# A change to a kernel

A Trainium2 kernel in raw Bass. Each change is traced through the code before it is run; then its result is given, and at the end why.

## The inputs

From the reference program:

~~~python
kernel_name = 'mk_macaron_d1_jaxref_r8_1a96ea'
~~~

The reference program's inputs, by name, type and shape:

~~~text
L0_attn_x: float32 [2, 1024, 128]
L0_attn_W_dkv: float32 [128, 32]
L0_attn_W_uk: float32 [32, 512]
L0_attn_W_uv: float32 [32, 512]
L0_attn_W_dq: float32 [128, 64]
L0_attn_W_uq: float32 [64, 512]
L0_attn_W_qr: float32 [64, 256]
L0_attn_W_kr: float32 [128, 32]
L0_attn_W_out: float32 [512, 128]
L0_attn_idx_wq: float32 [128, 256]
L0_attn_idx_wk: float32 [128, 64]
L0_attn_idx_w: float32 [4]
L0_attn_raw_delta: float32 [16]
L0_ffn_w_qkv: float32 [128, 384]
L0_ffn_w_o: float32 [128, 128]
L0_ffn_g1: float32 [128]
L0_ffn_b1: float32 [128]
L0_ffn_wg: float32 [128, 8]
L0_ffn_w1: float32 [8, 128, 512]
L0_ffn_bb1: float32 [8, 512]
L0_ffn_w2: float32 [8, 512, 128]
L0_ffn_bb2: float32 [8, 128]
L0_ffn_g2: float32 [128]
L0_ffn_b2: float32 [128]
~~~

## The kernel

This version passes the check below. Parts that the changes do not touch are left out, as marked.

~~~python
from contextlib import ExitStack
import numpy as np
import concourse.bass as bass
from concourse import mybir
F32 = mybir.dt.float32
BF16 = mybir.dt.bfloat16
U32 = mybir.dt.uint32
ALU = mybir.AluOpType
ACT = mybir.ActivationFunctionType
AX_X = mybir.AxisListType.X
P = 128
B, L, D = 2, 1024, 128
TOK = B * L
NT = TOK // P
TB = L // P
BANK = 512
NG = TOK // BANK
H, HD = 16, 8
PAIRS = B * H // 2
# ... lines 20 to 29 left out
NH, DH, DC, DCQ, DR = 8, 64, 32, 64, 32
NIH = 4
LW, KTS = 64, 96
NSEL = KTS - LW
HALF = DR // 2
BT = 16
NB = L // BT
GB = BT // 4
LP = L + P - BT
ROWKV = DC + 2 * DR
# ... lines 40 to 49 left out
def constants():
# ... lines 51 to 58 left out
    theta = (1.0 / f(10000.0) ** (f(2.0) * np.arange(HALF, dtype=f) / f(DR))).astype(f).astype(np.float64)
    a_sel = (LW + np.arange(P) % NSEL)[:, None] * theta[None, :]
    sign = np.where(np.arange(P) % DR < HALF, -1.0, 1.0)[:, None]
    c = {"ident": np.eye(P),
         "mask_qk": np.where(k > q, NEG, 0.0),
         "mask_kq": np.where(q > k, NEG, 0.0),
         "iota8": np.broadcast_to(np.arange(E), (P, E)),
         "nonlocal": np.where(k <= q, 3e38, -3e38),
         "keep": np.where(override, 0.0, 1.0),
         "fill": np.where(override, np.broadcast_to(sel, (P, NSEL)), 0.0),
         "mask_early": np.where(np.concatenate([np.broadcast_to(early, (P, P)), own], 1), 0.0, NEG),
         "mask_main": np.where(np.concatenate([main, own], 1), 0.0, NEG),
# ... lines 71 to 76 stand in the diff
    theta = (1.0 / np.float32(10000.0) ** (np.float32(2.0) * np.arange(HALF, dtype=np.float32) / np.float32(DR))).astype(np.float32)
    th = np.tile(theta.astype(np.float64), P // HALF)[:, None]
    t = np.arange(L)
    sign = np.where(np.arange(P) % DR < HALF, -1.0, 1.0)[:, None]
    tabs = []
    for pos in (t, np.where(t < LW, t, 2 * t - (LW - 1))):
        a = pos[None, :] * th
        tabs += [np.cos(a), sign * np.sin(a)]
    return np.ascontiguousarray(np.stack(tabs, 1).astype(np.float32))
# ... lines 86 to 91 left out
def build(nc, ins, const_ap, rot_ap, out):
    at, width = const_layout()
    ffn = {n[7:]: a for n, a in ins.items() if n.startswith("L0_ffn_")}
    attn = {n[8:]: a for n, a in ins.items() if n.startswith("L0_attn_")}
# ... lines 96 to 98 left out
    with ExitStack() as ctx:
        def sb(name, shape, dt=F32):
            return ctx.enter_context(nc.sbuf_tensor(name, shape, dt))
        def sem(name):
            return ctx.enter_context(nc.semaphore(name))
        bank = [ctx.enter_context(nc.psum_tensor(f"bank{i}", [P, BANK], F32)) for i in range(8)]
        const = sb("const", [P, width])
        def cst(name):
            o, n = at[name]
            return const[:, o:o + n]
# ... lines 109 to 123 left out
        w_qkv = sb("w_qkv", [P, 3 * D])
        w_o = sb("w_o", [P, D])
        wg = sb("wg", [P, E])
        gains = sb("gains", [P, 4, D])
        bb1 = sb("bb1", [P, E, FC])
        bb2 = sb("bb2", [E, D])
        bias1 = [sb(f"bias1_{i}", [P, FC]) for i in range(2)]
        WKV = sb("WKV", [P, 2 * DR + DC])
# ... lines 132 to 140 stand in the diff
        WOUT = sb("WOUT", [P, NH // 2, D])
        idx_w = sb("idx_w", [P, NIH])
        delta_col = sb("delta_col", [P, 6])
        delta_row = sb("delta_row", [P, 6, DR])
        rot_sel = sb("rot_sel", [P, 2 * DR])
        arena = sb("arena", [P, ARENA // 4])
        views = {}
        def view(part, shape, dt=F32, rows=P):
            n = int(np.prod(shape)) * (2 if dt == BF16 else 4) // 4
            off = views.get(part, 0)
            views[part] = off + n
            assert off + n <= ARENA // 4, (part, off + n)
            v = arena[0:rows, off:off + n]
            v = v if dt == F32 else v.bitcast(dt)
            if len(shape) == 1:
                return v
            names = "abcd"[:len(shape)]
            sizes = {x: m for x, m in zip(names, shape)}
            return v.rearrange(f"p ({' '.join(names)}) -> p {' '.join(names)}", **sizes)
# ... lines 160 to 166 left out
        VA = view("ffn", (PAIRS, 2, TB, STRIP))
# ... lines 168 to 178 left out
        QALL = view("sel", (NH, TOK), rows=96)
        OA = QALL[0:DC]
        RAW = QALL.rearrange("p h t -> p (h t)")
        KL = view("sel", (B, LP), rows=96)
        KVS = view("sel", (NT, ROWKV))
# ... lines 184 to 186 left out
        PRD = view("sel", (GB, 2 * DR))
        SM = [view("sel", (2 * P,)) for i in range(2)]
        PB = [view("sel", (2 * P,)) for i in range(2)]
        PTS = [view("sel", (2 * P,)) for i in range(2)]
        VW = [view("sel", (DC,)) for i in range(4)]
        IDX = view("sel", (NT * P // 4,)).bitcast(U32)
        col = view("sel", (2, 4))
        SC = view("sel", (L,))
        RL = [view("sel", (L,)) for i in range(2)]
        best = view("sel", (4, 8))
        bidx = view("sel", (4, 8)).bitcast(U32)
        bidf = view("sel", (2, NSEL))
# ... lines 199 to 210 stand in the diff
        idx8 = sb("idx8", [P, NT, 8], U32)
        idxf = sb("idxf", [P, NT, 2])
        g16 = sb("g16", [P, 4, NT])
# ... lines 214 to 218 left out
        x_loaded, const_loaded, w_loaded, sel_w_loaded = (sem(n) for n in ("x_loaded", "const_loaded", "w_loaded", "sel_w_loaded"))
        setup_done, filled = sem("setup_done"), sem("filled")
        var_ready, rstd_ready = sem("var_ready"), sem("rstd_ready")
        xn_ready, h_ready = sem("xn_ready"), sem("h_ready")
        turned, xt_ready = sem("turned"), sem("xt_ready")
        qk_done, p1_done, r1_done, p2_done, p3_done = (sem(n) for n in ("qk_done", "p1_done", "r1_done", "p2_done", "p3_done"))
        v_done, va_ready = sem("v_done"), sem("va_ready")
        rows_spilled = [sem(f"rows_spilled{b}") for b in range(B)]
        rows_loaded = [sem(f"rows_loaded{i}") for i in range(RING)]
        s1_done, max_done, mb_ready, mt_done, maxrow_ready = (sem(n) for n in ("s1_done", "max_done", "mb_ready", "mt_done", "maxrow_ready"))
        st_done, exp_done, pv_done, ot_ready, o_turned, att_done = (sem(n) for n in ("st_done", "exp_done", "pv_done", "ot_ready", "o_turned", "att_done"))
        o_done, r_done, gate_done, lg_ready, eg_ready, w8_ready = (sem(n) for n in ("o_done", "r_done", "gate_done", "lg_ready", "eg_ready", "w8_ready"))
        w8_turned, wt_ready, b2_done, acc0_ready = (sem(n) for n in ("w8_turned", "wt_ready", "b2_done", "acc0_ready"))
        a_done, gelu_done, y_done, acc_done = (sem(n) for n in ("a_done", "gelu_done", "y_done", "acc_done"))
        ew_loaded = [sem(f"ew_loaded{i}") for i in range(2)]
        x_ready = sem("x_ready")
        stored = sem("stored")
        raw_loaded, uqk_turned, uqk_ready, prep_done, prep_ready = (sem(n) for n in ("raw_loaded", "uqk_turned", "uqk_ready", "prep_done", "prep_ready"))
        delta_loaded, sig_ready, ang_ready, trig_ready, rot_sel_ready = (sem(n) for n in ("delta_loaded", "sig_ready", "ang_ready", "trig_ready", "rot_sel_ready"))
        qi_done, qi_ready, ki_done, ki_ready = (sem(n) for n in ("qi_done", "qi_ready", "ki_done", "ki_ready"))
# ... lines 239 to 252 stand in the diff
        block = ctx.enter_context(nc.Block())
        w1_d, w2_d = ffn["w1"], ffn["w2"].rearrange("e (c p) d -> e p c d", p=P)
        def sp_rows(sp, c, it, buf):
# ... lines 256 to 258 left out
            for s in range(2):
                for dst, src, axis in ((QB, q_rows, 1), (KB, k_rows, 0)):
                    rows = src[it:it + 1, s] if isinstance(it, int) else src[bass.ds(it, 1), s]
                    rows = rows.rearrange("a d r t -> r (a d) t").unsqueeze(axis).broadcast_to([3, 3, HD, L])
                    for i in range(3):
                        sp.dma_start(dst[buf][s][i * 3 * HD:(i + 1) * 3 * HD, :], rows[i]).then_inc(rows_loaded[buf], 16)
# ... lines 265 to 274 left out
        def sp_ffn(sp, c):
            if c:
                sp.wait_ge(x_ready, 2)
            sp_expert(sp, c, 0, 0)
            sp_expert(sp, c, 1, 1)
            for b in range(B):
                sp.wait_ge(p3_done, 8 * c + 8 // B * (b + 1))
                for src, dst in ((qparts, q_rows), (kparts, k_rows)):
                    sp.dma_start(dst[b * (PAIRS // B):(b + 1) * (PAIRS // B)].rearrange("j s d r t -> (j s d) r t"),
                                 src[:, :, b * L:(b + 1) * L]).then_inc(rows_spilled[b], 16)
# ... lines 285 to 296 left out
        def sp_sel(sp):
            sp.wait_ge(x_ready, 1)
            for dst, src in ((RAW[0:DCQ, 0:NH * DH], attn["W_uq"]), (RAW[0:DC, NH * DH:2 * NH * DH], attn["W_uk"]),
                             (RAW[0:DC, 2 * NH * DH:3 * NH * DH], attn["W_uv"])):
                sp.dma_start(dst, src).then_inc(raw_loaded, 16)
            sp.wait_ge(kv_ready, 4)
            for b in range(B):
                base = b * LP
                sp.dma_start(kv_rows[base + LW:base + LW + L].rearrange("(t p) n -> p t n", p=P),
                             KVS[:, b * TB:(b + 1) * TB, :]).then_inc(kv_stored, 16)
                sp.dma_start(kv_rows[base:base + LW], KVS[0:LW, b * TB, :]).then_inc(kv_stored, 16)
                tail = LP - LW - L
                sp.dma_start(kv_rows[base + LW + L:base + LP], KVS[0:tail, b * TB, :]).then_inc(kv_stored, 16)
            sp.wait_ge(relu_done, NT * NIH)
            sp.wait_ge(si_done, NT * NIH)
            sp.dma_start(ROT, rot_ap).then_inc(rot_loaded, 16)
            for n in range(2 * B):
                g, b = n // B, n % B
# ... lines 315 to 330 stand in the diff
            pool.memset(VA[:, :, :, :, HD:HD + 1], 1.0)
            pool.memset(MB[:, :, :], 0.0)
            for buf in range(RING):
                for s in range(2):
                    pool.drain()
                    pool.memset(QB[buf][s][64:MAXROW, :], 0.0)
                    pool.memset(KB[buf][s][64:MAXROW, :], 0.0)
                    pool.drain()
                    pool.memset(KB[buf][s][MAXROW:MAXROW + MAXROWS, :], 1.0)
            pool.drain()
            pool.memset(spare[:, 3:4], float(c)).then_inc(filled, 1)
        def pool_sel(pool):
            pool_rstd(pool, 3)
            pool.wait_ge(kv_stored, 16 * 3 * B)
            with pool.Fori(0, NT // 2) as i:
                for half in range(2):
                    pool.wait_ge(idx_ready, 8 * i + 4 * (half + 1))
                    pool.tensor_copy(IB[half][:, :], IDX[:, bass.ds((2 * i + half) * (P // 4), P // 4)]).then_inc(staged, 1)
                    pool.drain()
                    for k in range(P // BT):
                        pool.wait_ge(ob_done, C0 + i * (2 * P // BT) + half * (P // BT) + k - 3)
# ... lines 352 to 435 left out
        def pe_ffn(pe, c):
# ... lines 437 to 464 left out
            for gq in range(NG):
                pe.wait_ge(xt_ready, NG * (n_turn + 1) + gq + 1)
# ... lines 467 to 480 left out
            for gq in range(NG):
                pe.wait_ge(wt_ready, NG * c + gq + 1)
# ... lines 483 to 499 left out
        def pe_expert(pe, c, e, buf, visit):
            pe.wait_ge(ew_loaded[buf], 32 * (E // 2 * c + 1 + visit))
            for tb in range(NG + 1):
# ... lines 503 to 508 left out
                if tb >= 1:
# ... lines 510 to 513 left out
                    for t in range(4):
                        for f in range(FC):
                            m = pe.matmul(bank[4 + k][:, t * P:(t + 1) * P], H1[k][:, f, t * P:(t + 1) * P],
                                          W2[buf][:, f, :], start=(f == 0), stop=(f == FC - 1))
# ... lines 518 to 524 stand in the diff
            for k in range(2):
                for j in range(NH // 2):
                    o = (k + 1) * NH * DH + j * P
                    m = pe.transpose(bank[5][:, (4 * k + j) * DC:(4 * k + j + 1) * DC], RAW[0:DC, o:o + P], ident[0:DC, 0:DC])
            m.then_inc(uqk_turned, 1)
            pe.wait_ge(uqk_ready, 3)
            for h in range(NH):
                r, j = slice((h % 2) * DH, (h % 2 + 1) * DH), h // 2
# ... lines 533 to 541 stand in the diff
                          start=True, stop=True).then_inc(qi_done, 1)
            for n in range(4):
                pe.wait_ge(qi_ready, n + 1)
                pe.matmul(bank[n][:, :], WIK[:, :], XT[:, n * BANK:(n + 1) * BANK], start=True, stop=True).then_inc(ki_done, 1)
            for q in range(4):
                pe.wait_ge(qi_ready, 5 + q)
                for t in range(4):
                    m = pe.matmul(bank[4 + q][:, t * P:t * P + ROWKV], XT[:, (4 * q + t) * P:(4 * q + t + 1) * P], WKV[:, :],
# ... lines 550 to 554 left out
            for tile in range(NT):
                b, w = tile // TB, (tile % TB) * P + LW
                for h in range(NIH):
# ... lines 558 to 561 left out
                    for half in range((w + BANK - 1) // BANK):
                        lo, hi = half * BANK, min(w, (half + 1) * BANK)
                        m = pe.matmul(bank[2 * (u % 3) + half][:, 0:hi - lo], QI[r, h // 2, tile * P:(tile + 1) * P],
                                      KI[r, b * L + lo:b * L + hi], start=True, stop=True)
# ... lines 566 to 569 left out
            pe.wait_ge(relu_done, NT * NIH)
            pe.wait_ge(idx_ready, 4 * NT)
            for n in range(4):
                pe.matmul(bank[n][0:DCQ, :], WDQ[:, :], XT[:, n * BANK:(n + 1) * BANK], start=True, stop=True).then_inc(cq_done, 1)
            for n in range(4):
# ... lines 575 to 603 stand in the diff
                pe.wait_ge(idx_ready, 4 * tile)
            pe.transpose(bank[6][0:NSEL, 0:P], bidf[:, tile % 2, :], ident).then_inc(i_turned, 1)
        def run_blocks(eng, ahead, block_):
            with eng.Fori(0, B) as b:
                ahead(eng, b, b * NB, 0)
                for k in range(4):
                    block_(eng, b, b * NB + k, k, True, ahead)
                with eng.Fori(1, NB // 4 - 1) as i:
                    for k in range(4):
                        block_(eng, b, b * NB + i * 4 + k, k, False, ahead)
                for k in range(4):
                    block_(eng, b, b * NB + (NB - 4) + k, k, False, ahead if k < 3 else None)
# ... lines 616 to 619 left out
        def pe_local(pe, b, n, k):
            pe.wait_ge(qs_ready, n + 1)
            pe.wait_ge(sm_ready, C0 + n - 1)
            keys = KL.rearrange("p b t -> p (b t)")
            pe.matmul(bank[k % 2][:, 0:P], QS[k % 2], keys[:, bass.ds(n * BT + b * (LP - L), P)], start=True, stop=True)
        def pe_gt(pe, n, k):
            pe.wait_ge(rot_done, n + 1)
            pe.wait_ge(gts_ready, C0 + n - 1)
# ... lines 628 to 630 left out
        def pe_sel_scores(pe, n, k):
            pe.wait_ge(gts_ready, C0 + n + 1)
# ... lines 633 to 636 left out
        def pe_block(pe, b, n, k, early, ahead):
# ... lines 638 to 642 left out
            pe.wait_ge(pts_ready, C0 + n - 1)
# ... lines 644 to 649 left out
            pe.wait_ge(oa_ready, C0 + n - 1)
            pe.wait_ge(pts_ready, C0 + n + 1)
# ... lines 652 to 659 left out
        def act_turn(act, n):
            for g in range(NG):
                act.wait_ge(turned, NG * n + g + 1)
                act.activation(XT[:, g * BANK:(g + 1) * BANK], bank[g][:, :], ACT.Copy).then_inc(xt_ready, 1)
# ... lines 664 to 675 left out
        def act_maxrows(act, c, it, buf):
            act.wait_ge(mt_done, PAIRS * c + it + 1)
            for s in range(2):
                act.activation(QB[buf][s][MAXROW:MAXROW + MAXROWS, :],
                               bank[7][:, :].bitcast(BF16)[s * STRIP:s * STRIP + MAXROWS, :], ACT.Copy).then_inc(maxrow_ready, 1)
        def act_step(act, c, b, it, buf, left, visit):
# ... lines 682 to 688 left out
            act.activation(OT[:, :], bank[6][:, :], ACT.Copy).then_inc(ot_ready, 1)
            if left >= 1:
                act_exps(act, c, it + 1, (0,))
        def act_ffn(act, c):
            n_turn = (0, 4)[c]
            act_turn(act, n_turn)
            for n in range(9):
                if n < 8:
                    act.wait_ge(qk_done, 8 * c + n + 1)
                    blk = slice((n // 2) * BANK, (n // 2 + 1) * BANK)
                    act.activation((qparts, kparts)[n % 2][:, 0, blk], bank[4 + n % 4][:, :], ACT.Copy).then_inc(p1_done, 1)
                if n >= 1:
                    m = n - 1
                    act.wait_ge(r1_done, 8 * c + m + 1)
                    blk = slice((m // 2) * BANK, (m // 2 + 1) * BANK)
                    act.activation((qparts, kparts)[m % 2][:, 1, blk], rest[:, m % 2, :], ACT.Copy).then_inc(p2_done, 1)
            for g in range(NG):
                act.wait_ge(v_done, NG * c + g + 1)
                b, t0 = 4 * g // TB, 4 * g % TB
                for t in range(4):
                    dst = VA[:, b * (PAIRS // B):(b + 1) * (PAIRS // B), :, t0 + t, 0:HD].rearrange("p a s d -> p (a s) d")
# ... lines 710 to 717 left out
            act.activation(lg[:, :, :], lg[:, :, :], ACT.Exp).then_inc(eg_ready, 1)
            for gq in range(NG):
                act.wait_ge(w8_turned, NG * c + gq + 1)
                act.activation(WT[:, gq * BANK:(gq + 1) * BANK], bank[gq][0:E, :], ACT.Copy).then_inc(wt_ready, 1)
            for gq in range(NG):
                act.wait_ge(b2_done, NG * c + gq + 1)
                act.activation(ACC[:, 4 * gq:4 * gq + 4, :], bank[4 + gq][:, :].rearrange("p (t d) -> p t d", d=D), ACT.Copy)\
# ... lines 725 to 728 left out
        def act_expert(act, c, e, buf):
            act.activation(bias1[buf][:, :], bb1[:, :, :].rearrange("p e f -> p (e f)")[:, bass.ds(e * FC, FC)], ACT.Copy)
            act.drain()
            for tb in range(NG):
                u = E * NG * c + e * NG + tb
                act.wait_ge(y_done, Y0 + u - 1)
                for f in range(FC):
# ... lines 736 to 747 stand in the diff
            act.activation(UQT[:, :, :].rearrange("p a b -> p (a b)"), bank[4][:, 0:NH // 2 * DCQ], ACT.Copy).then_inc(uqk_ready, 1)
            act.activation(UKT[:, :, :].rearrange("p a b -> p (a b)"), bank[5][:, 0:NH // 2 * DC], ACT.Copy).then_inc(uqk_ready, 1)
            act.activation(UVT[:, :, :].rearrange("p a b -> p (a b)"), bank[5][:, NH // 2 * DC:NH * DC], ACT.Copy).then_inc(uqk_ready, 1)
            act.wait_ge(prep_done, 1)
# ... lines 752 to 767 stand in the diff
            act.wait_ge(ang_ready, 2)
            act.activation(delta_row[:, 3:5, 0:HALF], delta_row[:, 1:3, 0:HALF], ACT.Sin).then_inc(trig_ready, 1)
            act.activation(delta_col[:, 3:5], delta_col[:, 1:3], ACT.Sin).then_inc(trig_ready, 1)
            for tile in range(NT):
                w = (tile % TB) * P + LW
                for h in range(NIH):
                    u = tile * NIH + h
                    act.wait_ge(si_done, u + 1)
                    if u >= 2:
                        act.wait_ge(sc_used, u - 1)
                    for half in range((w + BANK - 1) // BANK):
                        lo, hi = half * BANK, min(w, (half + 1) * BANK)
                        m = act.activation(RL[u % 2][:, lo:hi], bank[2 * (u % 3) + half][:, 0:hi - lo], ACT.Relu)
# ... lines 781 to 783 left out
            act_index(act, NT - 1)
            for n in range(4):
                act.wait_ge(cq_done, n + 1)
# ... lines 787 to 810 stand in the diff
            src = bank[6][0:NSEL, 0:P].rearrange("p (g t) -> p t g", t=4)
            for t in range(4):
                act.activation(IDX[t * NSEL:(t + 1) * NSEL, tile * (P // 4):(tile + 1) * (P // 4)], src[:, t, :], ACT.Copy).then_inc(idx_ready, 1)
        def act_ahead(act, b, n, k):
            act_gt(act, n, k)
        def act_gt(act, n, k):
            act.wait_ge(s_done, C0 + n - 1)
            act.wait_ge(gt_done, n + 1)
            act.activation(GTS[k % 2][0:DC + DR].rearrange("p g n -> p (g n)"), bank[2 + k % 2][0:DC + DR, :], ACT.Copy).then_inc(gts_ready, 1)
        def act_block(act, b, n, k, early, ahead):
            act.wait_ge(tp_done, C0 + n - 1)
            act.wait_ge(sm_ready, C0 + n + 1)
            c = col[:, k % 2, :]
            act.activation(PB[k % 2], SM[k % 2], ACT.Exp, scale=SCALE2, bias=c[:, 1:2], accum_out=c[:, 2:3]).then_inc(pb_exp, 1)
            if ahead:
                act_gt(act, n + 1, (k + 1) % 4)
        def dve_norm(dve, src, dst, n, done, per):
# ... lines 828 to 833 left out
            dve.tensor_scalar(vareps[:, :], mv[:, :, 1], FFN_EPS, None, ALU.add).then_inc(var_ready, 1)
            dve.wait_ge(rstd_ready, n + 1)
            for t in range(NT):
                m = dve.tensor_scalar(dst[:, t, :], src[:, t, :], mv[:, t, 0:1], rstd[:, t:t + 1], ALU.subtract, ALU.mult)
                if done is not None and t % 4 == 3:
                    m.then_inc(done, 1)
# ... lines 840 to 888 left out
        def affine(dve, t, n, done):
            for k, op in ((0, ALU.mult), (1, ALU.add)):
                dve.drain()
                for g in range(NG):
                    m = dve.tensor_tensor(t[:, 4 * g:4 * g + 4, :], t[:, 4 * g:4 * g + 4, :],
                                          gains[:, 2 * n + k, :].unsqueeze(1).broadcast_to([P, 4, D]), op)
                    if k and done is not None:
                        m.then_inc(done, 1)
        def dve_ffn(dve, c):
            ln = (0, 4)[c]
            dve_norm(dve, X, XN, ln, xn_ready, 4)
            for n in range(9):
                if n < 8:
                    blk = slice((n // 2) * BANK, (n // 2 + 1) * BANK)
# ... lines 903 to 908 left out
                if n >= 1:
                    m = n - 1
                    blk = slice((m // 2) * BANK, (m // 2 + 1) * BANK)
                    dve.wait_ge(p2_done, 8 * c + m + 1)
                    p = (qparts, kparts)[m % 2]
                    dve.tensor_tensor(p[:, 2, blk], rest[:, m % 2, :], p[:, 1, blk], ALU.subtract).then_inc(p3_done, 1)
# ... lines 915 to 921 left out
            for gq in range(NG):
                dve.wait_ge(o_done, NG * c + gq + 1)
# ... lines 924 to 961 left out
            dve.tensor_tensor(W8[:, :, :], oh[:, 0, :, :], per_tile(2), ALU.mult).then_inc(w8_ready, 1)
# ... lines 963 to 967 left out
            for gq in range(NG):
                s = slice(4 * gq, 4 * gq + 4)
                dve.tensor_tensor(HN[:, s, :], HN[:, s, :], ACC[:, s, :], ALU.add)
            dve.drain()
            dve_norm(dve, HN, XN, ln + 2, None, 4)
            affine(dve, XN, 1, None)
            dve.drain()
            dve.scalar_tensor_tensor(X[:, :, :], XN[:, :, :], 0.5, X[:, :, :], ALU.mult, ALU.add).then_inc(x_ready, 1)
# ... lines 976 to 987 stand in the diff
                dve.scalar_tensor_tensor(rows[:, :, DC:ROWKV], src[:, :, 0:2 * DR], 0.0, rows[:, :, DC:ROWKV], ALU.max, ALU.add)\
                   .then_inc(kv_ready, 1)
            dve.wait_ge(sig_ready, 2)
            dr, dc = delta_row, delta_col
            for d, at_ in ((dr, lambda k: dr[:, k, 0:HALF]), (dc, lambda k: dc[:, k:k + 1])):
                dve.tensor_scalar(at_(2), at_(1), 1.0, None, ALU.add)
# ... lines 994 to 996 left out
                dve.tensor_scalar(at_(1), at_(5), -2.0 * np.pi, np.pi, ALU.mult, ALU.add)
                dve.drain()
                dve.tensor_scalar(at_(1), at_(1), 3.1415925, -3.1415925, ALU.min, ALU.max)
                dve.tensor_scalar(at_(2), at_(5), -np.pi, None, ALU.mult).then_inc(ang_ready, 1)
# ... lines 1001 to 1012 left out
            dve.tensor_tensor(dr[:, 1, :], dr[:, 1, :], cst("sign_row"), ALU.mult)
            dve.drain()
            dve.tensor_tensor(rot_sel[:, 0:DR], cst("cos_sel"), dr[:, 0, :], ALU.mult)
            dve.tensor_tensor(dr[:, 2, :], cst("sin_sel"), dr[:, 1, :], ALU.mult)
            dve.tensor_tensor(rot_sel[:, DR:], cst("sin_sel"), dr[:, 0, :], ALU.mult)
            dve.tensor_tensor(dr[:, 3, :], cst("cos_sel"), dr[:, 1, :], ALU.mult)
            dve.drain()
            dve.tensor_tensor(rot_sel[:, 0:DR], rot_sel[:, 0:DR], dr[:, 2, :], ALU.subtract)
            dve.tensor_tensor(rot_sel[:, DR:], rot_sel[:, DR:], dr[:, 3, :], ALU.add)
            for tile in range(NT):
                dve_select(dve, tile)
# ... lines 1024 to 1033 stand in the diff
                dve.memset(GTS[g][DC + DR:ROWKV], 0.0)
# ... lines 1035 to 1066 stand in the diff
            run_blocks(dve, dve_ahead, dve_block)
            for gq in range(NG):
                dve.wait_ge(mix_done, gq + 1)
                m = dve.tensor_tensor(X[:, 4 * gq:4 * gq + 4, :], X[:, 4 * gq:4 * gq + 4, :],
                                      bank[gq][:, :].rearrange("p (t d) -> p t d", d=D), ALU.add)
            m.then_inc(x_ready, 1)
            dve.drain()
        def dve_select(dve, tile):
            b, tt = tile // TB, tile % TB
            w = tt * P + LW
            for h in range(NIH):
                u = tile * NIH + h
                dve.wait_ge(relu_done, u + 1)
                dve.drain()
                if h == 0:
                    dve.tensor_scalar(SC[:, 0:w], RL[u % 2][:, 0:w], idx_w[:, h:h + 1], None, ALU.mult).then_inc(sc_used, 1)
                else:
                    dve.scalar_tensor_tensor(SC[:, 0:w], RL[u % 2][:, 0:w], idx_w[:, h:h + 1], SC[:, 0:w], ALU.mult, ALU.add)\
                       .then_inc(sc_used, 1)
# ... lines 1086 to 1106 left out
            dve.tensor_scalar(f, f, float(b * LP + LW), None, ALU.add).then_inc(best_ready, 1)
        def dve_queries(dve, n, k):
            src = QALL[:, :, bass.ds(n * BT, BT)].rearrange("p h (g t) -> p g h t", t=4)
            dve.wait_ge(s_done, C0 + n - 1)
            dve.tensor_scalar(QS[k % 2].rearrange("p (g h t) -> p g h t", g=GB, h=NH), src, 1.0, None, ALU.mult).then_inc(qs_ready, 1)
        def dve_attended(dve, n, k):
            dst = OA[:, :, bass.ds(n * BT, BT)].rearrange("p h (g t) -> p g h t", t=4)
            dve.wait_ge(ob_done, C0 + n + 1)
            dve.tensor_scalar(dst, bank[6 + k % 2][0:DC, 0:P].rearrange("p (g h t) -> p g h t", g=GB, h=NH), 1.0, None, ALU.mult)\
               .then_inc(oa_ready, 1)
# ... lines 1117 to 1119 left out
        def dve_rotate(dve, n, k):
# ... lines 1121 to 1124 left out
            dve.tensor_tensor(G[k][:, :, DC:DC + DR], PRD[:, :, 0:DR], PRD[:, :, DR:], ALU.add).then_inc(rot_done, 1)
        def dve_block(dve, b, n, k, early, ahead):
# ... lines 1127 to 1129 left out
            dve.wait_ge(pb_exp, C0 + n - 1)
            dve.wait_ge(s_done, C0 + n + 1)
# ... lines 1132 to 1135 left out
            dve.tensor_scalar(c[:, 1:2], c[:, 0:1], -SCALE2, None, ALU.mult).then_inc(sm_ready, 1)
# ... lines 1137 to 1140 left out
            dve.wait_ge(pb_exp, C0 + n + 1)
            dve.reciprocal(c[:, 3:4], c[:, 2:3])
            dve.drain()
            dve.tensor_scalar(PB[k % 2], PB[k % 2], c[:, 3:4], None, ALU.mult).then_inc(pn_ready, 1)
            dve.wait_ge(ob_done, C0 + n - 1)
            dve.wait_ge(tp_done, C0 + n + 1)
# ... lines 1147 to 1150 left out
        def _(sp):
            sp.dma_start(X[:, :, :], attn["x"].rearrange("b (t p) d -> p (b t) d", p=P)).then_inc(x_loaded, 16)
# ... lines 1153 to 1155 left out
            sp.wait_ge(x_ready, 3)
            sp.dma_start(out.rearrange("b (t p) d -> p (b t) d", p=P), X[:, :, :]).then_inc(stored, 16)
            sp.wait_ge(stored, 16)
        @block.gpsimd
# ... lines 1160 to 1173 stand in the diff
            pe.wait_ge(setup_done, 2)
            pe.wait_ge(w_loaded, 16 * 9)
            pe_ffn(pe, 0)
            pe_sel(pe)
            pe_ffn(pe, 1)
        @block.scalar
        def _(act):
            act.dma_start(const[:, :], const_ap).then_inc(const_loaded, 16)
            for dst, src in ((w_qkv[:, :], ffn["w_qkv"]), (w_o[:, :], ffn["w_o"]), (wg[:, :], ffn["wg"]),
                             (gains[:, 0, :], ffn["g1"].partition_broadcast(P)), (gains[:, 1, :], ffn["b1"].partition_broadcast(P)),
                             (gains[:, 2, :], ffn["g2"].partition_broadcast(P)), (gains[:, 3, :], ffn["b2"].partition_broadcast(P)),
                             (bb2[:, :], ffn["bb2"])):
                act.dma_start(dst, src).then_inc(w_loaded, 16)
            act.dma_start(bb1[:, :, :], ffn["bb1"].rearrange("e (f p) -> p e f", p=P), allow_slow_non_contiguous=True).then_inc(w_loaded, 16)
# ... lines 1188 to 1199 stand in the diff
                act.dma_start(delta_col[x * HALF:(x + 1) * HALF, 0:1], attn["raw_delta"].rearrange("(i a) -> i a", a=1)).then_inc(delta_loaded, 16)
            act.wait_ge(setup_done, 1)
            act.activation(spare[:, 1:2], spare[:, 0:1], ACT.Copy).then_inc(exp_done, EXP0)
            act.activation(spare[:, 2:3], spare[:, 0:1], ACT.Copy).then_inc(gelu_done, GELU0)
# ... lines 1204 to 1207 left out
        def _(dve):
# ... lines 1209 to 1213 left out
            dve.tensor_copy(mask_kq[:, :], cst("mask_kq")).then_inc(setup_done, 1)
# ... lines 1215 to 1221 left out
            for x in range(8):
                m = (s_done, sm_ready, gts_ready, pb_exp, tp_done, pts_ready, ob_done, oa_ready)[x]
                dve.memset(spare[:, 10 + x:11 + x], 0.0).then_inc(m, C0)
# ... lines 1225 to 1251 left out
~~~

## The check

Each version is built for the chip and then run in the instruction-level simulator with its race detector on. The run must end, and the outputs must be finite and agree with the reference within bounds. A version can fail by a data race, a semaphore race, a deadlock, NaN or inf, wrong values, a read of memory that it has not written, or a refusal by the build. The simulator fills memory that was never written with NaN and refuses most reads of bytes that still belong to an earlier tile.

## Change 1, to the kernel above

~~~diff
--- before.py
+++ after.py
@@ -71,6 +71,7 @@
          "cos_sel": np.concatenate([np.cos(a_sel)] * 2, 1),
          "sin_sel": np.concatenate([-np.sin(a_sel), np.sin(a_sel)], 1),
          "sign_row": np.broadcast_to(sign[:DR].T, (P, DR)),
+         "swap": np.eye(P)[np.arange(P) ^ HALF],
          "sign": sign}
     return {n: np.ascontiguousarray(v.astype(f)) for n, v in c.items()}
 def rotations():
@@ -132,9 +133,9 @@
         WIQ = sb("WIQ", [P, NIH * DH])
         WIK = sb("WIK", [P, 2 * DH])
         WDQ = sb("WDQ", [P, DCQ])
-        WQR = sb("WQR", [DCQ, 2, NH * DR])
+        WQR = sb("WQR", [DCQ, NH * DR])
         AQ = sb("AQ", [DCQ, NH * DC])
-        MO = sb("MO", [DC, NH, D])
+        MO = sb("MO", [P, NH * DC // P, D])
         UQT = sb("UQT", [P, NH // 2, DCQ])
         UKT = sb("UKT", [P, NH // 2, DC])
         UVT = sb("UVT", [P, NH // 2, DC])
@@ -199,12 +200,15 @@
         views["sel2"] = views["sel"]
         QI = view("sel", (2, TOK))
         KI = view("sel", (TOK,))
+        views["sel3"] = views["sel2"]
+        OAX = view("sel3", (NH * DC // P, TOK))
         CQ = view("sel2", (TOK,), rows=DCQ)
         ROT = view("sel2", (4, L))
         ATTf = ATT[:, :, :].rearrange("p t d -> p (t d)")
         HNf = HN[:, :, :].rearrange("p t d -> p (t d)")
         XNf = XN[:, :, :].rearrange("p t d -> p (t d)")
-        MU, MUS, QT, T1, QRD, QRL = ATTf[:, 0:L], ATTf[:, L:], HNf[:, 0:L], HNf[:, L:], XNf[:, 0:L], XNf[:, L:]
+        MU, QRD, QRL = ([t[:, i * L:(i + 1) * L] for i in range(2)] for t in (ATTf, HNf, XNf))
+        QT, T1 = RL, SC
         lg = sb("lg", [P, NT, E])
         pr = sb("pr", [P, NT, E])
         top8 = sb("top8", [P, NT, 8])
@@ -239,14 +243,16 @@
         kv_done, kv_log, kv_ready, kv_stored, kv_padded = (sem(n) for n in ("kv_done", "kv_log", "kv_ready", "kv_stored", "kv_padded"))
         si_done, relu_done, sc_used, best_ready, i_turned, idx_ready = (sem(n) for n in ("si_done", "relu_done", "sc_used", "best_ready", "i_turned", "idx_ready"))
         rot_loaded, rot_ready, cq_done, cq_ready = (sem(n) for n in ("rot_loaded", "rot_ready", "cq_done", "cq_ready"))
-        kt_done, kt_log, kt_mu, kt_c, kl_ready = (sem(n) for n in ("kt_done", "kt_log", "kt_mu", "kt_c", "kl_ready"))
-        qt_done, qt_ready, mu_done, mu_log, mu_ready, qr_ready = (sem(n) for n in ("qt_done", "qt_ready", "mu_done", "mu_log", "mu_ready", "qr_ready"))
-        q_placed = sem("q_placed")
+        kt_done, kt_log, kt_c, kl_ready = (sem(n) for n in ("kt_done", "kt_log", "kt_c", "kl_ready"))
+        qt_done, qt_ready, mu_done, mu_log, mu_ready = (sem(n) for n in ("qt_done", "qt_ready", "mu_done", "mu_log", "mu_ready"))
+        mus_done, qr_ready = sem("mus_done"), sem("qr_ready")
+        q_placed = [sem(f"q_placed{i}") for i in range(2)]
         vw_loaded = [sem(f"vw_loaded{i}") for i in range(4)]
         gathered = [sem(f"gathered{i}") for i in range(4)]
         staged = sem("staged")
         qs_ready, rot_done, gt_done, gts_ready, s_done, sm_ready = (sem(n) for n in ("qs_ready", "rot_done", "gt_done", "gts_ready", "s_done", "sm_ready"))
         pb_exp, pn_ready, tp_done, pts_ready, ob_done, oa_ready = (sem(n) for n in ("pb_exp", "pn_ready", "tp_done", "pts_ready", "ob_done", "oa_ready"))
+        oa_moved = [sem(f"oa_moved{b}") for b in range(B)]
         mix_done = sem("mix_done")
         C0 = 4
         EXP0, PV0, ATT0, GELU0, Y0, ACC0, MAX0, OTURN0, OT0 = S_RING, 2 * TB, 2, 4, 2, 2, S_RING, 1, 1
@@ -315,16 +321,28 @@
                 for src, row, ready in ((QT, 0, qt_ready), (QRD, DC, qr_ready), (QRL, DC + DR, qr_ready)):
                     sp.wait_ge(ready, 2 * (n + 1))
                     for h in range(4):
-                        sp.dma_start(QALL[row:row + DC, 4 * g + h, b * L:(b + 1) * L], src[h * DC:(h + 1) * DC, :]).then_inc(q_placed, 16)
+                        sp.dma_start(QALL[row:row + DC, 4 * g + h, b * L:(b + 1) * L], src[n % 2][h * DC:(h + 1) * DC, :]).then_inc(q_placed[n % 2], 16)
             sp.wait_ge(kv_stored, 16 * 3 * B)
             with sp.Fori(0, B) as b:
                 with sp.Fori(0, NB // 4) as i:
                     for k in range(4):
                         sp.wait_ge(ob_done, C0 + b * NB + i * 4 + k - 3)
                         sp.dma_start(VW[k], kv_rows[bass.ds(b * LP + i * (4 * BT) + k * BT, P), 0:DC]).then_inc(vw_loaded[k], 16)
+            for b in range(B):
+                sp.wait_ge(oa_ready, C0 + (b + 1) * NB)
+                for h in range(NH):
+                    sp.dma_start(OAX[h % 4 * DC:(h % 4 + 1) * DC, h // 4, b * L:(b + 1) * L], OA[:, h, b * L:(b + 1) * L]).then_inc(oa_moved[b], 16)
         def pool_rstd(pool, n):
             pool.wait_ge(var_ready, n + 1)
             pool.tensor_tensor(rstd[:, :], vareps[:, :], neghalf[:, :], ALU.pow).then_inc(rstd_ready, 1)
+        def pool_ffn(pool, c):
+            ln = (0, 4)[c]
+            if c:
+                pool.wait_ge(x_ready, 2)
+            pool_rstd(pool, ln)
+            pool_fill(pool, c)
+            for n in (ln + 1, ln + 2):
+                pool_rstd(pool, n)
         def pool_fill(pool, c):
             pool.memset(VA[:, :, :, :, HD:STRIP], 0.0)
             pool.drain()
@@ -518,7 +536,7 @@
                     m.then_inc(y_done, 1)
         def pe_sel(pe):
             pe_turn(pe, lambda t: XN[:, t, :], 3, xn_ready, NG)
-            pe.wait_ge(sel_w_loaded, 16 * 13)
+            pe.wait_ge(sel_w_loaded, 16 * 11)
             pe.wait_ge(raw_loaded, 16 * 3)
             for j in range(NH // 2):
                 pe.transpose(bank[4][:, j * DCQ:(j + 1) * DCQ], RAW[0:DCQ, j * P:(j + 1) * P], ident[0:DCQ, 0:DCQ])
@@ -533,9 +551,10 @@
                 pe.matmul(bank[6 + h % 2][0:DCQ, j * DC:(j + 1) * DC], UQT[r, j, :], UKT[r, j, :], start=True, stop=True)
             for h in range(NH):
                 r, j = slice((h % 2) * DH, (h % 2 + 1) * DH), h // 2
-                m = pe.matmul(bank[4 + h % 2][0:DC, j * D:(j + 1) * D], UVT[r, j, :], WOUT[r, j, :], start=True, stop=True)
+                m = pe.matmul(bank[4][h % 4 * DC:(h % 4 + 1) * DC, h // 4 * D:(h // 4 + 1) * D], UVT[r, j, :], WOUT[r, j, :],
+                              start=True, stop=True)
             m.then_inc(prep_done, 1)
-            pe.wait_ge(prep_ready, 4)
+            pe.wait_ge(prep_ready, 3)
             for n in range(8):
                 pe.wait_ge(xt_ready, NG * 3 + n // 2 + 1)
                 pe.matmul(bank[n][:, :], WIQ[:, (n % 2) * P:(n % 2 + 1) * P], XT[:, (n // 2) * BANK:(n // 2 + 1) * BANK],
@@ -575,29 +594,40 @@
                 pe.matmul(bank[4 + n][0:ROWKV, :], WKV[:, :], XT[:, n * BANK:(n + 1) * BANK], start=True, stop=True).then_inc(kt_done, 1)
             pe.wait_ge(cq_ready, 4)
             pe.wait_ge(kl_ready, 1)
+            pe_raw_queries(pe, 0)
             for n in range(2 * B):
-                g, b = n // B, n % B
+                if n + 1 < 2 * B:
+                    pe_raw_queries(pe, n + 1)
                 for half in range(2):
-                    blk = slice(b * L + half * BANK, b * L + (half + 1) * BANK)
                     if n >= 1:
-                        pe.wait_ge(qt_ready, 2 * (n - 1) + half + 1)
-                    pe.matmul(bank[half][:, :], AQ[:, g * P:(g + 1) * P], CQ[:, blk], start=True, stop=True).then_inc(qt_done, 1)
-                    for sw in range(2):
-                        if n >= 1:
-                            pe.wait_ge(mu_ready, 4 * (n - 1) + 2 * half + sw + 1)
-                        pe.matmul(bank[2 + 2 * half + sw][:, :], WQR[:, sw, g * P:(g + 1) * P], CQ[:, blk], start=True, stop=True)\
-                          .then_inc(mu_done, 1)
-            pe.wait_ge(mu_ready, 4 * 2 * B)
+                        pe.wait_ge(qr_ready, 2 * n)
+                    pe.wait_ge(mu_ready, 2 * n + half + 1)
+                    pe.matmul(bank[4 + half][:, :], cst("swap"), MU[n % 2][:, half * BANK:(half + 1) * BANK], start=True, stop=True)\
+                      .then_inc(mus_done, 1)
+            pe.wait_ge(qr_ready, 2 * 2 * B)
             pe.wait_ge(qt_ready, 2 * 2 * B)
             run_blocks(pe, pe_ahead, pe_block)
-            pe.wait_ge(oa_ready, C0 + B * NB)
             for gq in range(NG):
+                if gq % (NG // B) == 0:
+                    pe.wait_ge(oa_moved[gq // (NG // B)], 16 * NH)
                 for t in range(4):
                     tile = 4 * gq + t
-                    for h in range(NH):
-                        m = pe.matmul(bank[gq][:, t * P:(t + 1) * P], OA[:, h, tile * P:(tile + 1) * P], MO[:, h, :],
-                                      start=(h == 0), stop=(h == NH - 1))
+                    for x in range(NH * DC // P):
+                        m = pe.matmul(bank[gq][:, t * P:(t + 1) * P], OAX[:, x, tile * P:(tile + 1) * P], MO[:, x, :],
+                                      start=(x == 0), stop=(x == NH * DC // P - 1))
                 m.then_inc(mix_done, 1)
+        def pe_raw_queries(pe, n):
+            g, b = n // B, n % B
+            for half in range(2):
+                blk = slice(b * L + half * BANK, b * L + (half + 1) * BANK)
+                if n >= 1:
+                    pe.wait_ge(qt_ready, 2 * (n - 1) + half + 1)
+                pe.matmul(bank[half][:, :], AQ[:, g * P:(g + 1) * P], CQ[:, blk], start=True, stop=True).then_inc(qt_done, 1)
+                if n >= 2:
+                    pe.wait_ge(mu_ready, 2 * (n - 2) + half + 1)
+                pe.matmul(raw_bank(n, half)[:, :], WQR[:, g * P:(g + 1) * P], CQ[:, blk], start=True, stop=True).then_inc(mu_done, 1)
+        def raw_bank(n, half):
+            return bank[(2, 6)[n % 2] + half]
         def pe_index(pe, tile):
             pe.wait_ge(best_ready, tile + 1)
             if tile >= 1:
@@ -736,12 +766,11 @@
                     act.wait_ge(a_done, u * FC + f + 1)
                     act.activation(H1[tb % 2][:, f, :], bank[f][:, :], ACT.Gelu_apprx_tanh,
                                    bias=bias1[buf][:, f:f + 1]).then_inc(gelu_done, 1)
-        def act_log(act, dst, src, done):
-            act.activation(dst, src, ACT.Abs)
+        def act_log(act, t):
             act.drain()
-            act.activation(dst, dst, ACT.Exp, scale=-1.0)
+            act.activation(t, t, ACT.Exp, scale=-1.0)
             act.drain()
-            act.activation(dst, dst, ACT.Ln, bias=1.0).then_inc(done, 1)
+            return act.activation(t, t, ACT.Ln, bias=1.0)
         def act_sel(act):
             act_turn(act, 3)
             act.wait_ge(uqk_turned, 1)
@@ -752,16 +781,15 @@
             for k in range(2):
                 act.activation(AQ[:, :].rearrange("p (j s c) -> p s j c", s=2, c=DC)[:, k],
                                bank[6 + k][0:DCQ, 0:NH // 2 * DC].rearrange("p (j c) -> p j c", c=DC), ACT.Copy).then_inc(prep_ready, 1)
-            for k in range(2):
-                act.activation(MO[:, :, :].rearrange("p (j s) d -> p s j d", s=2)[:, k],
-                               bank[4 + k][0:DC, :].rearrange("p (j d) -> p j d", d=D), ACT.Copy).then_inc(prep_ready, 1)
+            act.activation(MO[:, :, :].rearrange("p a d -> p (a d)"), bank[4][:, 0:NH * DC // P * D], ACT.Copy).then_inc(prep_ready, 1)
             for n in range(8):
                 act.wait_ge(qi_done, n + 1)
                 act.activation(QI[:, n % 2, (n // 2) * BANK:(n // 2 + 1) * BANK], bank[n][:, :], ACT.Copy).then_inc(qi_ready, 1)
             for q in range(4):
                 act.wait_ge(kv_done, q + 1)
                 src = bank[4 + q][:, :].rearrange("p (t n) -> p t n", n=P)[:, :, 0:2 * DR]
-                act_log(act, KVS[:, 4 * q:4 * q + 4, DC:ROWKV], src, kv_log)
+                act.activation(KVS[:, 4 * q:4 * q + 4, DC:ROWKV], src, ACT.Abs)
+            act_log(act, KVS[:, :, DC:ROWKV]).then_inc(kv_log, 1)
             act.wait_ge(delta_loaded, 16 * 9)
             act.activation(delta_row[:, 1, 0:HALF], delta_row[:, 0, 0:HALF], ACT.Exp, scale=-1.0).then_inc(sig_ready, 1)
             act.activation(delta_col[:, 1:2], delta_col[:, 0:1], ACT.Exp, scale=-1.0).then_inc(sig_ready, 1)
@@ -787,24 +815,26 @@
                 act.activation(CQ[:, n * BANK:(n + 1) * BANK], bank[n][0:DCQ, :], ACT.Copy).then_inc(cq_ready, 1)
             for n in range(4):
                 act.wait_ge(kt_done, n + 1)
-                act_log(act, MU[0:2 * DR, 0:BANK] if n % 2 == 0 else MU[0:2 * DR, BANK:L], bank[4 + n][0:2 * DR, :], kt_log)
+                act.activation(ATTf[0:2 * DR, n * BANK:(n + 1) * BANK], bank[4 + n][0:2 * DR, :], ACT.Abs)
                 b, t = n // 2, (n % 2) * BANK
                 act.activation(KL[0:DC, b, LW + t:LW + t + BANK], bank[4 + n][2 * DR:ROWKV, :], ACT.Copy).then_inc(kt_c, 1)
-                if n % 2 == 1:
-                    act.wait_ge(kt_mu, n + 1)
+            act_log(act, ATTf[0:2 * DR, :]).then_inc(kt_log, 1)
             act.wait_ge(kl_ready, 1)
+            act.wait_ge(sc_used, NT * NIH)
             for n in range(2 * B):
+                if n >= 2:
+                    act.wait_ge(q_placed[n % 2], 16 * 12 * (n // 2))
                 for half in range(2):
                     act.wait_ge(qt_done, 2 * n + half + 1)
-                    if n >= 1 and half == 0:
-                        act.wait_ge(q_placed, 16 * 12 * n)
-                    act.activation(QT[:, half * BANK:(half + 1) * BANK], bank[half][:, :], ACT.Copy).then_inc(qt_ready, 1)
-                    for sw in range(2):
-                        act.wait_ge(mu_done, 4 * n + 2 * half + sw + 1)
-                        if n >= 1:
-                            act.wait_ge(qr_ready, 2 * n)
-                        act_log(act, (MU, MUS)[sw][:, half * BANK:(half + 1) * BANK], bank[2 + 2 * half + sw][:, :], mu_log)
-            act.wait_ge(q_placed, 16 * 12 * 2 * B)
+                    act.activation(QT[n % 2][:, half * BANK:(half + 1) * BANK], bank[half][:, :], ACT.Copy).then_inc(qt_ready, 1)
+                if n >= 2:
+                    act.wait_ge(qr_ready, 2 * (n - 1))
+                for half in range(2):
+                    act.wait_ge(mu_done, 2 * n + half + 1)
+                    act.activation(MU[n % 2][:, half * BANK:(half + 1) * BANK], raw_bank(n, half)[:, :], ACT.Abs)
+                act_log(act, MU[n % 2]).then_inc(mu_log, 1)
+            for i in range(2):
+                act.wait_ge(q_placed[i], 16 * 12 * B)
             run_blocks(act, act_ahead, act_block)
         def act_index(act, tile):
             act.wait_ge(i_turned, tile + 1)
@@ -976,12 +1006,12 @@
             dve.drain()
         def dve_sel(dve):
             dve_norm(dve, X, XN, 3, xn_ready, 4)
-            dve.wait_ge(sel_w_loaded, 16 * 13)
+            dve.wait_ge(sel_w_loaded, 16 * 11)
             for n in range(4):
                 dve.wait_ge(ki_done, n + 1)
                 dve.tensor_copy(KI[:, n * BANK:(n + 1) * BANK], bank[n][:, :]).then_inc(ki_ready, 1)
             for q in range(4):
-                dve.wait_ge(kv_log, q + 1)
+                dve.wait_ge(kv_log, 1)
                 src = bank[4 + q][:, :].rearrange("p (t n) -> p t n", n=P)
                 rows = KVS[:, 4 * q:4 * q + 4, :]
                 dve.tensor_copy(rows[:, :, 0:DC], src[:, :, 2 * DR:ROWKV])
@@ -1024,10 +1054,10 @@
             dve.wait_ge(rot_loaded, 16)
             for k in range(2):
                 co, si = ROT[:, 2 * k, :], ROT[:, 2 * k + 1, :]
-                dve.tensor_scalar(MUS, si, dc[:, 2:3], None, ALU.mult)
+                dve.tensor_scalar(QRD[0], si, dc[:, 2:3], None, ALU.mult)
                 dve.tensor_scalar(T1, co, dc[:, 1:2], None, ALU.mult)
                 dve.drain()
-                dve.scalar_tensor_tensor(co, co, dc[:, 0:1], MUS, ALU.mult, ALU.add)
+                dve.scalar_tensor_tensor(co, co, dc[:, 0:1], QRD[0], ALU.mult, ALU.add)
                 dve.scalar_tensor_tensor(si, si, dc[:, 0:1], T1, ALU.mult, ALU.add)
                 dve.drain()
             for g in range(2):
@@ -1035,32 +1065,33 @@
             dve.memset(KL[DC:DC + DR, :, :], 0.0)
             for n in range(4):
                 b, t = n // 2, slice((n % 2) * BANK, (n % 2 + 1) * BANK)
-                dve.wait_ge(kt_log, n + 1)
-                m = MU[0:2 * DR, t]
+                dve.wait_ge(kt_log, 1)
+                m = ATTf[0:2 * DR, n * BANK:(n + 1) * BANK]
                 dve.scalar_tensor_tensor(m, bank[4 + n][0:2 * DR, :], 0.0, m, ALU.max, ALU.add)
                 dve.drain()
-                dve.tensor_tensor(QRD[0:DR, t], m[0:DR], ROT[0:DR, 0, t], ALU.mult)
-                dve.tensor_tensor(QRL[0:DR, t], m[DR:2 * DR], ROT[DR:2 * DR, 1, t], ALU.mult).then_inc(kt_mu, 1)
-                dve.drain()
-                dve.tensor_tensor(KL[DC + DR:, b, LW + (n % 2) * BANK:LW + (n % 2 + 1) * BANK], QRD[0:DR, t], QRL[0:DR, t], ALU.add)
+                dve.tensor_tensor(QRD[0][0:DR, t], m[0:DR], ROT[0:DR, 0, t], ALU.mult)
+                dve.tensor_tensor(QRL[0][0:DR, t], m[DR:2 * DR], ROT[DR:2 * DR, 1, t], ALU.mult)
+                dve.drain()
+                dve.tensor_tensor(KL[DC + DR:, b, LW + (n % 2) * BANK:LW + (n % 2 + 1) * BANK], QRD[0][0:DR, t], QRL[0][0:DR, t], ALU.add)
             dve.wait_ge(kt_c, 4)
             dve.drain()
             dve.tensor_copy(KL[:, :, 0:LW], KL[:, :, LW:2 * LW])
             m = dve.tensor_copy(KL[:, :, LW + L:LP], KL[:, :, LW:LW + LP - L - LW])
             m.then_inc(kl_ready, 1)
             for n in range(2 * B):
+                halves = [slice(half * BANK, (half + 1) * BANK) for half in range(2)]
+                dve.wait_ge(mu_log, n + 1)
                 for half in range(2):
-                    t = slice(half * BANK, (half + 1) * BANK)
-                    for sw in range(2):
-                        dve.wait_ge(mu_log, 4 * n + 2 * half + sw + 1)
-                        m = (MU, MUS)[sw][:, t]
-                        dve.scalar_tensor_tensor(m, bank[2 + 2 * half + sw][:, :], 0.0, m, ALU.max, ALU.add).then_inc(mu_ready, 1)
-                dve.drain()
-                if n >= 1:
-                    dve.wait_ge(q_placed, 16 * 12 * n)
-                for k, dst in ((0, QRD), (1, QRL)):
-                    dve.tensor_tensor(dst, MU, ROT[:, 2 * k, :], ALU.mult)
-                    dve.tensor_tensor(T1, MUS, ROT[:, 2 * k + 1, :], ALU.mult)
+                    m = MU[n % 2][:, halves[half]]
+                    dve.scalar_tensor_tensor(m, raw_bank(n, half)[:, :], 0.0, m, ALU.max, ALU.add).then_inc(mu_ready, 1)
+                dve.drain()
+                if n >= 2:
+                    dve.wait_ge(q_placed[n % 2], 16 * 12 * (n // 2))
+                for k, dst in ((0, QRD[n % 2]), (1, QRL[n % 2])):
+                    dve.tensor_tensor(dst, MU[n % 2], ROT[:, 2 * k, :], ALU.mult)
+                    for half in range(2):
+                        dve.wait_ge(mus_done, 2 * n + half + 1)
+                        dve.tensor_tensor(T1[:, halves[half]], bank[4 + half][:, :], ROT[:, 2 * k + 1, halves[half]], ALU.mult)
                     dve.drain()
                     dve.tensor_tensor(dst, dst, T1, ALU.add).then_inc(qr_ready, 1)
                     dve.drain()
@@ -1160,14 +1191,9 @@
         def _(pool):
             pool.memset(neghalf[:, :], -0.5)
             pool.memset(spare[:, 0:1], 0.0).then_inc(setup_done, 1)
-            pool_fill(pool, 0)
-            for n in range(3):
-                pool_rstd(pool, n)
+            pool_ffn(pool, 0)
             pool_sel(pool)
-            pool.wait_ge(x_ready, 2)
-            pool_fill(pool, 1)
-            for n in range(4, 7):
-                pool_rstd(pool, n)
+            pool_ffn(pool, 1)
         @block.tensor
         def _(pe):
             pe.wait_ge(const_loaded, 16)
@@ -1188,12 +1214,9 @@
             for dst, src in ((WKV[:, 0:DR], attn["W_kr"]), (WKV[:, DR:DR + HALF], attn["W_kr"][:, HALF:]),
                              (WKV[:, DR + HALF:2 * DR], attn["W_kr"][:, 0:HALF]), (WKV[:, 2 * DR:], attn["W_dkv"]),
                              (WIQ[:, :], attn["idx_wq"]), (WIK[:, 0:DH], attn["idx_wk"]), (WIK[:, DH:], attn["idx_wk"]),
-                             (WDQ[:, :], attn["W_dq"]), (WQR[:, 0, :], attn["W_qr"]),
+                             (WDQ[:, :], attn["W_dq"]), (WQR[:, :], attn["W_qr"]),
                              (idx_w[:, :], attn["idx_w"].partition_broadcast(P))):
                 act.dma_start(dst, src).then_inc(sel_w_loaded, 16)
-            for x in range(2):
-                act.dma_start(WQR[:, 1, :].rearrange("p (h x i) -> p h x i", h=NH, x=2)[:, :, x, :],
-                              attn["W_qr"].rearrange("p (h x i) -> p h x i", h=NH, x=2)[:, :, 1 - x, :]).then_inc(sel_w_loaded, 16)
             act.dma_start(WOUT[:, :, :], attn["W_out"].rearrange("(j p) d -> p j d", p=P)).then_inc(sel_w_loaded, 16)
             act.dma_start(delta_row[:, 0, 0:HALF], attn["raw_delta"].partition_broadcast(P)).then_inc(delta_loaded, 16)
             for x in range(P // HALF):
~~~

### Trace

1. The diff, hunk by hunk.
- constants: adds "swap", a 128x128 permutation p -> p^16.
- Buffers: WQR loses its swapped half. MO becomes [128, 2, 128].
- Views: OAX (2 x 2048 words) starts at QI's offset, over CQ and part of ROT. MU, QRD and QRL become pairs of halves of ATT, HN and XN. QT becomes RL and T1 becomes SC.
- Semaphores: kt_mu goes. mus_done and oa_moved[b] arrive. q_placed becomes a pair.
- SP: placements read src[n % 2] and increment q_placed[n % 2]. OA is moved into OAX per batch.
- Pool: pool_ffn wraps rstd and fill.
- PE: sel_w_loaded 11, MO packed in bank 4, prep_ready 3, raw queries one ahead, swap matmuls in banks 4 and 5, mix over OAX.
- ACT: act_log over larger pieces, with new waits.
- DVE: kv_log and kt_log each waited at 1, the rotation reads banks 4 and 5, q_placed[n % 2] waits.
- Weight loads: two WQR swap loads go.

2. Weight count. The list holds four WKV pieces, WIQ, two WIK, WDQ, WQR and idx_w, ten in all, and WOUT makes 11. Both waits at 16 * 11 match. `const_loaded` precedes PE's use of "swap". The table satisfies swap[p, p^16] = 1 and is symmetric, so its transpose does no harm. const_layout is left out.

3. MO. Head h writes bank 4 at quadrant h % 4, columns (h//4)*128, from row group (h % 2)*64. Could two row tiles hit one bank and quadrant? Heads 0 and 4 share quadrant 0 and both use rows 0-63; heads 1 and 5 share quadrant 1 and both use rows 64-127. The Trainium skill puts the measured collision at bank x quadrant, so none arises. Nothing accumulates there, so a repeated start flag costs nothing. `uqk_ready, 3` frees bank 4 from ACT's earlier reads. Increments of prep_ready are 2 + 1 = 3.

4. KVS log. ACT writes Abs for q = 0..3, drains inside act_log, and increments kv_log once after Ln. DVE's wait at 1 covers every q, and kv_ready still receives four increments.

5. KT part. ATTf[0:64, n*512:(n+1)*512] is distinct for each n, so dropping kt_mu overwrites nothing. DVE reads after kt_log 1. Does ACT's first MU[0] write in the query loop hit DVE's reads? `act.wait_ge(kl_ready, 1)` follows those reads and a drain. QRD[0] reuse between n=0 and n=2 has n=1's drains between.

6. QT = RL, T1 = SC. ACT writes QT[0] after `sc_used, NT * NIH`, so DVE has read every RL. SC is DVE's own buffer, with drains in dve_select before its last results. HN and XN have no other reader left at that point.

7. Query loop on PE. For n=0, raw(0) uses banks 0, 1, 2, 3 and raw(1) uses 0, 1, 6, 7 after qt_ready 1 and 2. Banks 4-7 were released by kl_ready. The swap matmul waits mu_ready 1 and 2. For n=1, raw(2) reuses banks 2 and 3 after mu_ready 1 and 2; the swap waits qr_ready 2, after DVE's last read of banks 4 and 5. For n=3 there is no raw call, and the swap waits qr_ready 6 and mu_ready 7 and 8.

8. Can this loop deadlock? ACT at n=2 waits q_placed[0] 192, fed by SP's n=0, which needs qt_ready 2 and qr_ready 2. DVE n=0 needs mus_done 1 and 2, and PE issues those after raw(1), which only needs qt_ready 2. The chain is acyclic. At n=3 the same holds with q_placed[1]. ACT's wait `qr_ready, 2 * (n - 1)` guards MU[n % 2], and DVE's mus_done waits cover PE's read of it.

9. Are q_placed waits ambiguous? n=2's placements need qt_ready 6, which ACT raises only after q_placed[0] reached 192. All twelve n=0 DMAs have landed by then, so the value 192 has one meaning. The final ACT waits are 16 * 12 * 2 = 384 each.

10. Who orders placements before QALL's readers? n maps to (g, b): 0 = (0,0), 1 = (0,1), 2 = (1,0), 3 = (1,1). n=2 writes heads 4-7 of batch 0. The first block's `dve_queries` reads `QALL[:, :, bass.ds(n * BT, BT)]` for all heads of batch 0, columns 0-15. Its only wait is `s_done, C0 + n - 1` = 3, met by the seed of C0 = 4.
In the old loop DVE at n=3 waited `q_placed, 16 * 12 * 3` = 576, so placements 0, 1 and 2 had landed and batch 0 was complete. The new waits are q_placed[0] >= 192 at n=2 and q_placed[1] >= 192 at n=3. These cover placements 0 and 1 only. Placement 2 is awaited by nothing on DVE.

11. Is placement 2 ordered through another engine? ACT waits for both at 384 after its loop, but DVE's loop ends on mu_log 4 and mus_done 8. mu_log 4 comes from ACT's n=3 body, which waited q_placed[1] at 192 and not q_placed[0] at 384. PE waits no q_placed. SP issues n=2's QRD and QRL DMAs after qr_ready 6 and carries on; issue is not completion, and the Trainium skill says only the full semaphore count shows that the data landed. `run_blocks(dve, ...)` directly follows the loop. The body of dve_ahead is left out, but it is an untouched part and q_placed is now a list, so no unchanged wait can name it. rot_done and gathered concern kv rows, not these DMAs. Nothing printed closes the gap: the DMA writes to heads 4-7, rows 0-95, columns 0-15 and DVE's read of them are unordered.

12. Batch 1, including placement 3, is read much later. DVE's block 0 waits pb_exp from ACT's block, which follows ACT's waits at 384, so batch 1 is ordered. Only the earliest batch 0 reads, before the first ACT result, are exposed.

13. OAX. CQ and ROT have their last reads before the blocks. OA moves for b wait `oa_ready, C0 + (b + 1) * NB`, and PE waits 16 * 8 on oa_moved[b]. MO's layout, head 4x + p//32, matches OAX. Pool_ffn keeps the x_ready 2 wait before fill.

14. Weighing: no cycle, shape or count fault appears. The one fault is the lost cover of placement 2 by the split semaphore. Timing may often let the DMAs land during DVE's n=3 work, so values might be right, yet no wait orders them, which a race detector should report on the first block's query read. The forecast is a data race on QALL.

Verdict before the run: it fails with a data race (chance of passing: 8 in 100).

### Result

The version failed with a data race.

~~~text
RaceCondition: Single-core race (core 0)
READ(arena) without proper synchronization with prior op WRITE(arena) that updates q_placed0 to 208, but this READ only waited on q_placed0 >= 192. The prior op is SDMA packets on HWDGE queue of SP (qSPDynamicHW) engines 0,1,2,3,4,5,6,7,8,9,10,11,12,13,14,15 (#263 on engine 0).
Prior Instruction I-420 :  SP DMACopy wait:S[qt_ready]>=6 out=[dt.float32@arena_set+8192:[[34816, 32], [1, 1024]]] in=[dt.float32@arena_set+26472:[[34816, 32], [1, 1024]]] queue=qSPDynamicHW mode=Copy oob_is_err=True cce_op=AluOpType.bypass single_packet=False ant_dge_precooked=False  update:S[q_placed0]+=16
Current Instruction I-14397 : DVE TensorScalarPtr out=[dt.float32@arena_set+21728:[[34816, 96], [1, 128]]] in=[dt.float32@arena_set:R[DVE_tmp_14402][[34816, 96], [4, 4], [2048, 8], [1, 4]], 1] op0=AluOpType.mult reverse0=False op1=AluOpType.bypass reverse1=False apply_transpose=False is_tensor_scalar_addr=False is_scalar_tensor_tensor=False is_tensor_tensor_scan=False negate_second_output=False  update:S[qs_ready]++1
~~~

## Trying a fix

Steps 10 and 11 found it: I-420 is an n=2 placement, issued after qt_ready 6, raising q_placed0 to 208, while DVE's I-14397 query read had waited only for 192. DVE needs both counts at 384 before its blocks; ACT's equal waits come too late for the first reads.

~~~diff
--- before.py
+++ after.py
@@ -1096,4 +1096,6 @@
                     dve.tensor_tensor(dst, dst, T1, ALU.add).then_inc(qr_ready, 1)
                     dve.drain()
+            for i in range(2):
+                dve.wait_ge(q_placed[i], 16 * 12 * B)
             run_blocks(dve, dve_ahead, dve_block)
             for gq in range(NG):
~~~

Each semaphore receives two passes of twelve DMAs, 2 * 12 * 16 = 384, so both waits are reachable and cover every placement before the first query read. SP's last placements need only qt_ready 8 and qr_ready 8, which DVE raises inside its loop before the new waits, so no cycle arises. The remaining risk is a second fault hidden behind this one, in the OAX moves, the packed MO or the left-out block code. Chance of passing: 87 in 100.

The patched version passed the check.

The run confirms that the patch cures the fault; it was not run on a chip. "DVE needs both counts at 384" is too strong: the exposed reads need only `q_placed[0]`, since the batch 1 reads follow ACT's waits. In "`qt_ready` 8 and `qr_ready` 8, which DVE raises", ACT raises `qt_ready`; there is still no cycle.

## Why change 1 failed

The deciding rule comes from the Trainium skill's DMA page: only the full completion count shows that the data has landed. Before the change, DVE's wait at n=3 on the single semaphore asked for 16 * 12 * 3 = 576, which covered the placements of n=0, 1 and 2. A chip has no such order in the failing version either, so stale queries are possible there (not run).

The trace in hindsight. The forecast was right. Steps 10 and 11 decided it.

Step 11 inferred from `q_placed` having become a list that the left-out body of `dve_ahead` holds no such wait; the message bears this out. Step 2 left `const_layout` unseen.

Step 3 rests on collisions measured within one bank and quadrant. The Trainium skill's PSUM page also quotes AWS that different row tiles may not access one bank at the same time. The heads in bank 4 alternate row groups, and the patched version keeps this, so its pass does not settle the chip.

To carry over. When one cumulative DMA semaphore is split into several, recompute for every consuming engine which transfers its last waits still cover. A final wait on another engine protects only the reads that depend on that engine's later work.
